# A change to a kernel

A Trainium2 kernel in raw Bass. Each change is traced through the code before it is run; then its result is given, and at the end why.

## The inputs

From the reference program:

~~~python
kernel_name = 'mk_adaln_ffn_d1_seqx_r4_5651e8'
_drawn_inputs = setup_inputs
def setup_inputs(seed: int=0):
    np.random.seed(seed)
    _w = jnp.asarray
    def _rec_inputs():
        import jax
        import jax.numpy as jnp
        _rk = jax.random.key(seed)
        x = 7.22e-05 + 1 * jax.random.normal(jax.random.fold_in(_rk, 1), (8, 512, 256), jnp.float32)
        _lenS = 512 - jax.random.randint(jax.random.fold_in(_rk, 7), (8,), 0, max(1, 512 // 4) + 1, jnp.int32)
        _lenS2 = 512 - jax.random.randint(jax.random.fold_in(_rk, 8), (8,), 0, max(1, 512 // 4) + 1, jnp.int32)
        cond_2048 = 0.997298 + 0.498944 * jax.random.normal(jax.random.fold_in(_rk, 11), (8, 512), jnp.float32)
        return (x, cond_2048)
    x, cond_2048 = _rec_inputs()
    def _L0_cond_setup():
        import jax, jax.numpy as jnp
        import numpy as np
        EPS_IN = 1e-05
        EPS_DM = 1e-08
        def _dcoef(weight, style):
            return jax.lax.rsqrt(jnp.einsum('oi,bi->bo', jnp.square(weight), jnp.square(style)) + EPS_DM)
        key = jax.random.key(seed)
        ks = jax.random.split(key, 7)
        B, S, H = (8, 256, 256)
        lim = 1.0 / np.sqrt(H)
        u = lambda k, shp: jax.random.uniform(k, shp, jnp.float32, -lim, lim)
        return {'x': jax.random.normal(ks[0], (B, S, H), jnp.float32), 'q_weight': u(ks[1], (H, H)), 'k_weight': u(ks[2], (H, H)), 'v_weight': u(ks[3], (H, H)), 'w_weight': u(ks[4], (H, H)), 'u_weight': u(ks[5], (H, H)), 'styles': jax.random.normal(ks[6], (B, 2 * H), jnp.float32) * 0.5 + 1.0, 'num_heads': 16}
    _L0_cond_all = _L0_cond_setup()
    _L0_cond_in = {k: v for k, v in _L0_cond_all.items() if k in ('q_weight', 'k_weight', 'v_weight', 'w_weight', 'u_weight')}
    del _L0_cond_all
    def _L0_ffn_setup():
        import jax, jax.numpy as jnp
        import numpy as np
        INT8_MAX = 127.0
        def _absmax_scale(x, axes):
            amax = jnp.max(jnp.abs(x), axis=axes, keepdims=True)
            return jnp.maximum(amax, 1e-12) / INT8_MAX
        key = jax.random.key(seed)
        k1, k2 = jax.random.split(key)
        lhs = jax.random.normal(k1, (4, 2048, 256), dtype=jnp.float32)
        rhs = jax.random.normal(k2, (256, 256), dtype=jnp.float32)
        return {'lhs': lhs, 'rhs': rhs}
    _L0_ffn_all = _L0_ffn_setup()
    _L0_ffn_in = {k: v for k, v in _L0_ffn_all.items() if k in ('rhs',)}
    del _L0_ffn_all
    return {'x': x, 'cond_2048': cond_2048, 'L0_cond_q_weight': _L0_cond_in['q_weight'], 'L0_cond_k_weight': _L0_cond_in['k_weight'], 'L0_cond_v_weight': _L0_cond_in['v_weight'], 'L0_cond_w_weight': _L0_cond_in['w_weight'], 'L0_cond_u_weight': _L0_cond_in['u_weight'], 'L0_ffn_rhs': _L0_ffn_in['rhs']}
def setup_inputs(seed=0):
    import zlib
    import numpy as np
    out = dict(_drawn_inputs(seed))
    spreads = {}
    factors = {}
    for name, (base, spread) in spreads.items():
        noise = np.random.default_rng([zlib.crc32(name.encode()), seed]).standard_normal(out[name].shape)
        drawn = base * np.exp(spread * noise) if base else spread * noise
        out[name] = jnp.asarray(drawn.astype(out[name].dtype))
    for name, factor in factors.items():
        out[name] = (out[name] * factor).astype(out[name].dtype)
    return out
~~~

## The kernel

This version passes the check below. Parts that the changes do not touch are left out, as marked.

~~~python
from contextlib import ExitStack
import concourse.bass as bass
from concourse import mybir
F32 = mybir.dt.float32
F32R = mybir.dt.float32r
BF16 = mybir.dt.bfloat16
I32 = mybir.dt.int32
ALU = mybir.AluOpType
ACT = mybir.ActivationFunctionType
AX = mybir.AxisListType
P = 128
INT8_MAX = 127.0
BF16_ONES = 0x803F80 / 2.0 ** 23
MAGIC = 1.5 * 2.0 ** 23
EPS_NORM, EPS_DEMOD, EPS_AMAX = 1e-5, 1e-8, 1e-12
SAFE_SCORE = 60.0
Q_PARTS = (0, 0, 0, 1, 1, 2)
K_PARTS = (2, 0, 1, 1, 0, 0)
UPPER_BITS = -4096
PART_PRODUCTS = ((0, 0), (0, 1), (1, 0))
WQ, WK, WV, WW, WU = range(5)
class Tally:
    def __init__(self, sem):
        self.sem, self.base, self.count = sem, 0, 0
    def value(self):
        return self.base + self.count
    def loop(self, index, per_turn):
        self.start, self.per_turn = self.value(), per_turn
        self.base, self.count = index * per_turn + self.start, 0
    def end_loop(self, turns):
        assert self.count == self.per_turn, (self.count, self.per_turn)
        self.base, self.count = self.start + turns * self.per_turn, 0
def adaln_ffn_kernel(nc, x, cond, wq, wk, wv, ww, wu, rhs, out):
    B, S, H = x.shape
    NH, D = 16, H // 16
    KT = S // P
    HC = H // P
    G = NH // 4
    HG = P // D
    NB = len(Q_PARTS)
    BIAS = NB * D
    ROWS = BIAS + 3
    DV = 32
    ROUNDS = G * KT
    UNITS = 2 * ROUNDS
    SETUP_USES, ROW_USES, RHS_USES, A_USES, Z_USES = 7, 2, 3, 12, 12
    STEP_USES = A_USES + Z_USES
    NW = 3
    M_USES = NH * KT + 1
    STACK = 2 * NB * 16
    no_shift_dram = nc.dram_tensor("no_shift_dram", (3, NH, S), BF16).ap()
    rows_dram = nc.dram_tensor("rows_dram", (B, 3, H), F32).ap()
    ctx = ExitStack()
    with ctx:
        def sb(name, shape, dt=F32):
            return ctx.enter_context(nc.sbuf_tensor(name, shape, dt))
        def sem(name):
            return ctx.enter_context(nc.semaphore(name))
# ... lines 59 to 119 left out
        o_t2 = sb("o_t2", [P, HC, S])
# ... lines 121 to 126 left out
        y_qt = sb("y_qt", [P, HC, S], BF16)
        res = rest[:, 2:4, :].rearrange("p n t -> p (n t)").rearrange("p (k h) -> p k h", k=KT)
        x_res = sb("x_res", [P, KT, H])
        scores = ctx.enter_context(nc.psum_tensor("scores", [P, 4, S], F32))
        o_acc = ctx.enter_context(nc.psum_tensor("o_acc", [P, S], F32))
        work = ctx.enter_context(nc.psum_tensor("work", [P, NW, S], F32))
# ... lines 133 to 142 left out
        work_ready, work_freed = sem("work_ready"), sem("work_freed")
# ... lines 144 to 152 left out
        on_ready, ot_ready, yq_ready, yqt_ready = sem("on_ready"), sem("ot_ready"), sem("yq_ready"), sem("yqt_ready")
# ... lines 154 to 156 left out
        FULL = ([("on", q) for q in range(KT)] + [("ot", i) for i in range(2)] + [("xt", c) for c in range(HC)]
# ... lines 158 to 160 left out
        A_KINDS = ("xt", "fold", "q", "k", "bound", "v")
        assert len(FULL) == STEP_USES + ROW_USES + RHS_USES
        def uses(has_a, has_z, prologue=False):
            def kept(kind):
                own = {"rows": prologue, "rhs": not prologue and not has_z}
                return own[kind] if kind in own else has_a if kind in A_KINDS else has_z
            return {u: n for n, u in enumerate([u for u in FULL if kept(u[0])])}
        def uses_before(t):
            return t * STEP_USES + (FIRST_STEP + A_USES + RHS_USES - STEP_USES)
        FIRST_STEP = SETUP_USES + A_USES + ROW_USES
        PAIRS = (B - 2) // 2
        def run_steps(eng, step, tally=None, per_turn=0):
            step(None, 0, has_a=True, has_z=False, base=SETUP_USES, bank=SETUP_USES, prologue=True)
            step(0, 0, has_a=True, has_z=False, base=FIRST_STEP, bank=FIRST_STEP)
            with eng.Fori(0, PAIRS) as pair:
                if tally is not None:
                    tally.loop(pair, per_turn)
                for odd in range(2):
                    t = pair * 2 + (1 + odd)
                    step(t, (1 + odd) % 2, has_a=True, has_z=True, base=uses_before(t), bank=uses_before(1 + odd))
            if tally is not None:
                tally.end_loop(PAIRS)
            step(B - 1, (B - 1) % 2, has_a=False, has_z=True, base=uses_before(B - 1), bank=uses_before(B - 1))
        LAST_Z = uses_before(B - 1) + Z_USES
        block = ctx.enter_context(nc.Block())
        @block.sync
        def _(sp):
            def load_x(a):
                sp.dma_start(x_sb[:, :, :], x[a].rearrange("(k p) h -> p k h", p=P)).then_inc(x_loaded, 16)
                sp.dma_start(rows[:, 0, :], cond[a, 0:H].partition_broadcast(P)).then_inc(style_loaded, 16)
            def load_rows(a):
                sp.dma_start(rows[:, 1:4, :], rows_dram[a].partition_broadcast(P)).then_inc(rows_loaded, 16)
# ... lines 193 to 204 left out
            def wait(semaphore, value):
                sp.wait_ge(semaphore, value)
                sp.sem_inc(spare, 1)
            def step(t, par, has_a, has_z, base, bank, prologue=False):
                a = 0 if prologue else t + 1
                pa = 0 if prologue else 1 - par
# ... lines 211 to 257 left out
        def _(pool):
# ... lines 259 to 274 left out
            def demodulation():
# ... lines 276 to 298 left out
                pool.wait_ge(cols_ready, 2)
            def step(t, par, has_a, has_z, base, bank, prologue=False):
                at = uses(has_a, has_z, prologue)
                a = 0 if prologue else t + 1
                pa = 0 if prologue else 1 - par
                if has_a:
# ... lines 305 to 325 left out
                    if has_z:
                        pool.wait_ge(work_ready, base + (at[("y", 1)] + 1))
                    pool.wait_ge(rows_loaded, a * 16 + 16)
                    for c in range(HC):
# ... lines 330 to 334 left out
            def add_residual(z):
                pool.wait_ge(res_loaded, z * 16 + 16)
                for i in range(2):
                    two = slice(2 * i, 2 * i + 2)
                    pool.wait_ge(res_ready, z * 2 + (i + 1))
                    nc.gpsimd.tensor_tensor(res[:, two, :], res[:, two, :], x_res[:, two, :], ALU.add
                                            ).then_inc(res_added, 1)
            def store(z):
                pool.wait_ge(res_added, z * 2 + 4)
                pool.sem_inc(spare, 1)
                nc.gpsimd.dma_start(out[z].rearrange("(k p) h -> p k h", p=P), res[:, :, :]).then_inc(pool_stored, 16)
            run_steps(pool, step)
            add_residual(B - 1)
        @block.scalar
        def _(act):
            act.dma_start(cond_nat, cond[:, :]).then_inc(cond_loaded, 16)
            for m, w in ((WK, wk), (WW, ww)):
                act.dma_start(w_nat[:, m, :, :], w.rearrange("(c p) i -> p c i", p=P)).then_inc(w_loaded[m], 16)
            act.dma_start(rhs_nat[:, :, :], rhs.rearrange("(c p) o -> p c o", p=P)).then_inc(rhs_loaded, 16)
            for m in range(5):
                act.wait_ge(wt_ready, m + 1)
                nc.scalar.activation(w_sq[:, m, :, :], w_t[m], ACT.Square).then_inc(w_sq_ready, 1)
            act.wait_ge(demod_summed, 1)
            nc.scalar.activation(demod[:, :, :], demod_sum[:, :, :], ACT.Sqrt).then_inc(root_ready, 1)
            def high_part(a, n, base, bank, at, prologue):
                use = at[("k" if n % 2 else "q", n // 2)]
                act.wait_ge(work_ready, base + (use + 1))
                if n % 2 == 0:
                    act.wait_ge(col_ready, a + 1)
                if not prologue:
                    act.wait_ge(stack_loaded[n // 2], a * STACK)
                scale = col_now[:, n // 2:n // 2 + 1] if n % 2 == 0 else 1.0
                nc.scalar.activation(parts[:, n, 0, :], work[:, (bank + use) % NW, :], ACT.Copy,
                                     scale=scale).then_inc(hi_ready, 1)
            def save_o(t, g):
                act.wait_ge(pv_done, t * ROUNDS + KT * (g + 1))
                nc.scalar.activation(o_t[:, g, :], o_acc[:, :], ACT.Copy).then_inc(o_saved, 1)
            def step(t, par, has_a, has_z, base, bank, prologue=False):
                at = uses(has_a, has_z, prologue)
                if prologue:
                    for n in range(4):
                        high_part(0, n, base, bank, at, True)
                    return
                for r in range(ROUNDS):
                    for u in (2 * r, 2 * r + 1):
                        act.wait_ge(st_ready, t * UNITS + (u + 1))
                        if u % 2 == 0 and (r >= 2 or has_z):
                            act.wait_ge(pv_done, t * ROUNDS + (r - 1))
                        pair = 2 * (u % 2)
                        nc.scalar.activation(probs[:, r % 2, pair:pair + 2, :], scores[:, pair:pair + 2, :],
                                             ACT.Exp).then_inc(exp_done, 1)
                    if r % KT == 0 and r > 0:
                        save_o(t, r // KT - 1)
                    if r == 0 and has_z:
                        save_o(t - 1, G - 1)
                    if has_a and 7 <= r <= 10:
                        high_part(t + 1, r - 7, base, bank, at, False)
            run_steps(act, step)
            save_o(B - 1, G - 1)
        @block.vector
        def _(dve):
            chain = Tally(dve_step)
            def link(instruction):
                instruction.then_inc(dve_step, 1)
                chain.count += 1
                dve.wait_ge(dve_step, chain.value())
            def use_wait(n):
                dve.wait_ge(work_ready, n + 1)
            def bank_of(n):
                return work[:, n % NW, :]
            def split(hi, lo, value):
                top = upper[:, :] if len(hi.shape) == 2 else upper[:, :].rearrange("p (c o) -> p c o", c=HC)
                link(nc.vector.tensor_scalar(top.bitcast(I32), value.bitcast(I32), UPPER_BITS, None, ALU.bitwise_and))
                nc.vector.tensor_copy(hi, top)
                link(nc.vector.tensor_tensor(lo, value, top, ALU.subtract))
            def modulate(a):
                dve.wait_ge(x_loaded, a * 16 + 16)
                dve.wait_ge(style_loaded, a * 16 + 16)
                link(nc.vector.tensor_tensor(x_sb[:, :, :], x_sb[:, :, :],
                                             rows[:, 0, :].unsqueeze(1).broadcast_to([P, KT, H]), ALU.mult))
            def measure():
                for k in range(KT):
                    last = nc.vector.bn_stats(stats[:, k, :], x_sb[:, k, :])
                link(last)
                dve.sem_inc(spare, 1)
                for k in range(KT):
                    last = nc.vector.bn_aggr(mv[:, k, :], stats[:, k, :])
                link(last)
                nc.vector.tensor_scalar(var_eps[:, :], mv[:, :, 1], EPS_NORM, None, ALU.add).then_inc(var_ready, 1)
            def normalise_x(a):
                dve.wait_ge(rstd_ready, a + 1)
                for k in range(KT):
                    last = nc.vector.tensor_scalar(x_sb[:, k, :], x_sb[:, k, :], mv[:, k, 0:1], rstd[:, k:k + 1],
                                                   ALU.subtract, ALU.mult)
                last.then_inc(xn_ready, 1)
            def demodulation_rows(ready):
                link(nc.vector.tensor_copy(demod_rows[:, 0:2, :],
                                           ready("rows", 0)[0:B, :].rearrange("b (m o) -> b m o", m=2)))
                dve.sem_inc(work_freed, 1)
                link(nc.vector.tensor_copy(demod_rows[:, 2, :], ready("rows", 1)[0:B, 0:H]))
                dve.sem_inc(work_freed, 1)
                dve.sem_inc(demod_rows_ready, 1)
            def right_operand(ready):
                link(nc.vector.tensor_copy(rhs_t[:, :, :], ready("rhs", 0).rearrange("p (c k) -> p c k", c=HC)))
                dve.sem_inc(work_freed, 1)
                link(nc.vector.tensor_reduce(rhs_amax[:, :], rhs_t[:, :, :], AX.X, ALU.max, apply_absolute_value=True))
                link(nc.vector.tensor_scalar(rhs_scale[:, :], rhs_amax[:, :], EPS_AMAX, 1.0 / INT8_MAX, ALU.max, ALU.mult))
                link(nc.vector.reciprocal(rhs_inv[:, :], rhs_scale[:, :]))
                for c in range(HC):
                    link(nc.vector.tensor_scalar(rhs_t[:, c, :], rhs_t[:, c, :], rhs_inv[:, c:c + 1], -INT8_MAX,
                                                 ALU.mult, ALU.max))
                link(nc.vector.tensor_scalar(rhs_t[:, :, :], rhs_t[:, :, :], INT8_MAX, MAGIC, ALU.min, ALU.add))
                dve.wait_ge(const_ready, 2)
                for c in range(HC):
                    last = nc.vector.tensor_scalar(rhs_diag[:, c, :], ident[:, :], rhs_scale[:, c:c + 1], None, ALU.mult)
                last.then_inc(rhs_ready, 1)
                nc.vector.tensor_scalar(rhs_q[:, :, :], ready("rhs", 1).rearrange("p (c o) -> p c o", c=HC), MAGIC, None,
                                        ALU.subtract).then_inc(work_freed, 1)
                nc.vector.tensor_copy(rhs_scale_row[:, :], ready("rhs", 2)[:, 0:H]).then_inc(work_freed, 1)
            link(nc.vector.memset(head_ones[:, :], 0.0))
            dve.wait_ge(const_ready, 2)
            with nc.allow_low_precision("sums of zeros and one 1"):
                link(nc.vector.tensor_reduce(head_ones[:, 0:HG], ident[:, :].rearrange("p (d h) -> p h d", h=HG), AX.X,
                                             ALU.add))
            use_wait(0)
            link(nc.vector.tensor_copy(cond_t[:, :, :], bank_of(0)[:, 0:2 * HC * B].rearrange("p (c b) -> p c b", b=B)))
            dve.sem_inc(work_freed, 1)
            link(nc.vector.tensor_tensor(cond_sq[:, :, :], cond_t[:, :, :], cond_t[:, :, :], ALU.mult))
            for m in range(5):
                use_wait(1 + m)
                dst = w_t[m].rearrange("p c o -> p (c o)")
                src = bank_of(1 + m)
                if m in (WQ, WK):
                    dst = dst.rearrange("p (k d h) -> p k d h", d=D, h=HG)
                    src = src.rearrange("p (k h d) -> p k d h", d=D, h=HG)
                nc.vector.tensor_copy(dst, src).then_inc(wt_ready, 1)
                dve.wait_ge(wt_ready, m + 1)
                dve.sem_inc(work_freed, 1)
            modulate(0)
            measure()
# ... lines 475 to 477 left out
            link(nc.vector.tensor_scalar(demod_sum[:, :, :],
                                         bank_of(6)[:, 0:5 * HC * B].rearrange("p (c b) -> p c b", b=B),
                                         EPS_DEMOD, None, ALU.add))
            dve.sem_inc(work_freed, 1)
            dve.sem_inc(demod_summed, 1)
            dve.wait_ge(root_ready, 1)
            nc.vector.reciprocal(demod[:, :, :], demod[:, :, :]).then_inc(inverse_ready, 1)
            def step(t, par, has_a, has_z, base, bank, prologue=False):
                at = uses(has_a, has_z, prologue)
                a = 0 if prologue else t + 1
                pa = 0 if prologue else 1 - par
                pz = 1 - par
                def ready(kind, n):
                    use = at[(kind, n)]
                    dve.wait_ge(work_ready, base + (use + 1))
                    return work[:, (bank + use) % NW, :]
                def v_and_skip(k):
                    both = ready("v", k)
                    nc.vector.tensor_tensor(v_aug[:, pa, k, :, 0:D], both[:, 0:H].rearrange("p (h d) -> p h d", d=D),
                                            rows[:, 1, :].rearrange("p (h d) -> p h d", d=D), ALU.mult)
                    nc.vector.tensor_tensor(skip[:, pa, k, :], both[:, H:2 * H], rows[:, 3, :], ALU.mult
                                            ).then_inc(v_ready, 1)
                    dve.wait_ge(v_ready, a * KT + (k + 1))
                    dve.sem_inc(work_freed, 1)
                if has_a and has_z:
                    modulate(a)
                    measure()
                if has_z:
                    z_normalise(ready)
                if has_a and not prologue:
                    normalise_x(a)
                if has_z:
                    z_features(ready)
                if has_a:
                    for c in range(HC):
                        split(x_t[:, 0, c, :], x_t[:, 1, c, :], ready("xt", c))
                        dve.sem_inc(work_freed, 1)
                        dve.sem_inc(xt_ready, 1)
                if not prologue and not has_z:
                    right_operand(ready)
                if prologue:
# ... lines 519 to 524 left out
                if has_a:
# ... lines 526 to 529 left out
                    for n in range(4):
                        g = n // 2
                        if n == 3:
                            bank_fold = ready("fold", 0).rearrange("p (c o) -> p c o", c=HC)
                            split(vs_w[:, 0, :, H:2 * H], vs_w[:, 1, :, H:2 * H], bank_fold)
                            dve.sem_inc(work_freed, 1)
                            dve.sem_inc(fold_ready, 1)
                        bank_qk = ready("k" if n % 2 else "q", g)
                        dve.wait_ge(hi_ready, a * 4 + (n + 1))
                        if n % 2:
                            link(nc.vector.tensor_tensor(rest[:, n, :], bank_qk, parts[:, n, 0, :], ALU.subtract))
                        else:
                            dve.wait_ge(col_ready, a + 1)
                            link(nc.vector.scalar_tensor_tensor(rest[:, n, :], bank_qk, col_now[:, g:g + 1],
                                                                parts[:, n, 0, :], ALU.mult, ALU.subtract))
                        dve.sem_inc(work_freed, 1)
                        nc.vector.tensor_copy(parts[:, n, 1, :], rest[:, n, :]).then_inc(mid_ready, 1)
                        last = nc.vector.tensor_tensor(squares[:, n, :], parts[:, n, 0, :], parts[:, n, 0, :], ALU.mult)
                    last.then_inc(squares_ready, 1)
                    dve.wait_ge(rows_loaded, a * 16 + 16)
                    v_and_skip(0)
                    ready_bound = at[("bound", 0)]
                    norms = work[:, (bank + ready_bound) % NW, :]
                    dve.wait_ge(norms_summed, a + 1)
                    nc.vector.reduce_max(norm_max[:, :], norms, AX.X).then_inc(norms_ready, 1)
                    link(nc.vector.tensor_copy(norm_row[:, :], ready("bound", 0)[0:1, 0:P]))
                    dve.sem_inc(work_freed, 1)
                    by_group = norm_row[:, :].rearrange("o (g w) -> o g w", g=HC)
                    link(nc.vector.tensor_tensor(norm_prod[:, :, :], by_group[:, :, 0:HG], by_group[:, :, 32:32 + HG],
                                                 ALU.mult))
                    link(nc.vector.tensor_reduce(bound[:, :], norm_prod[:, :, :], AX.XY, ALU.max))
                    if not prologue:
                        dve.wait_ge(m_ready, a * M_USES)
                        dve.wait_ge(shift_loaded, a * 48)
                    nc.vector.tensor_scalar(flag[:, :], bound[:, :], SAFE_SCORE * SAFE_SCORE, None, ALU.is_le
                                            ).then_inc(flag_ready, 1)
                    for k in range(1, KT):
                        v_and_skip(k)
                    if prologue:
                        modulate(1)
                        measure()
                    row_shift(a)
                if has_z:
                    if has_a:
                        dve.wait_ge(low_ready, a * 4 + 4)
                    z_product(t - 1, ready)
            def row_shift(a):
                dve.wait_ge(flag_ready, a + 1)
                dve.sem_inc(spare, 1)
                small = dve.value_load(flag[0:1, 0:1], min_val=0, max_val=1)
                with dve.If(small == 1):
                    dve.sem_inc(m_freed, M_USES)
                with dve.Else():
                    for k in range(KT):
                        for h in range(NH):
                            n = k * NH + h
                            dve.wait_ge(m_ready, a * M_USES + (n + 1))
                            nc.vector.reduce_max(row_max[:, k, h:h + 1], work[:, n % NW, :], AX.X).then_inc(m_freed, 1)
                    dve.wait_ge(m_ready, a * M_USES + M_USES)
                    m_t = work[0:NH, 0, :]
                    nc.vector.tensor_scalar(shift[:, 0, :], m_t, -1.0, None, ALU.mult)
                    dve.drain()
                    nc.vector.scalar_tensor_tensor(shift_rest[:, :], m_t, -1.0, shift[:, 0, :], ALU.mult, ALU.subtract)
                    dve.drain()
                    nc.vector.tensor_copy(shift[:, 1, :], shift_rest[:, :])
                    dve.drain()
                    nc.vector.tensor_tensor(shift[:, 2, :], shift_rest[:, :], shift[:, 1, :], ALU.subtract
                                            ).then_inc(m_freed, 1)
                    dve.wait_ge(m_freed, a * M_USES + M_USES)
                    dve.sem_inc(spare, 1)
                dve.sem_inc(shift_ready, 1)
            def z_normalise(ready):
                for q in range(KT):
                    o = ready("on", q).rearrange("p (h e) -> p h e", e=DV)
                    link(nc.vector.reciprocal(inv_den[:, q, :], o[:, :, D]))
                    link(nc.vector.tensor_tensor(o_nat[:, q, :].rearrange("p (h d) -> p h d", d=D), o[:, :, 0:D],
                                                 inv_den[:, q, :].unsqueeze(2).broadcast_to([P, NH, D]), ALU.mult))
                    dve.sem_inc(on_ready, 1)
                    dve.sem_inc(work_freed, 1)
            def z_features(ready):
                for i in range(2):
                    link(nc.vector.tensor_copy(o_t2[:, :, 2 * i * P:2 * (i + 1) * P],
                                               ready("ot", i).rearrange("p (c t) -> p c t", c=HC)))
                    dve.sem_inc(ot_ready, 1)
                    dve.sem_inc(work_freed, 1)
            def z_quantise(ready, pz):
                for i in range(2):
                    two = slice(2 * i, 2 * i + 2)
                    y = y_q[:, two, :]
                    link(nc.vector.tensor_tensor(y, ready("y", i).rearrange("p (k o) -> p k o", k=2),
                                                 skip[:, pz, two, :], ALU.add))
                    dve.sem_inc(work_freed, 1)
                    link(nc.vector.tensor_reduce(amax[:, two], y, AX.X, ALU.max, apply_absolute_value=True))
                    link(nc.vector.tensor_scalar(y_scale[:, two], amax[:, two], EPS_AMAX, 1.0 / INT8_MAX,
                                                 ALU.max, ALU.mult))
                    link(nc.vector.reciprocal(y_inv[:, two], y_scale[:, two]))
                    for k in range(2):
                        last = nc.vector.tensor_scalar(y_q[:, 2 * i + k, :], y[:, k, :],
                                                       y_inv[:, 2 * i + k:2 * i + k + 1], -INT8_MAX,
                                                       ALU.mult, ALU.max)
                    link(last)
                    nc.vector.tensor_scalar(y_q[:, two, :], y_q[:, two, :], INT8_MAX, MAGIC, ALU.min, ALU.add
                                            ).then_inc(yq_ready, 1)
            def z_product(z, ready):
                for i in range(2):
                    link(nc.vector.tensor_scalar(y_qt[:, :, 2 * i * P:2 * (i + 1) * P],
                                                 ready("yqt", i).rearrange("p (c t) -> p c t", c=HC), MAGIC, None,
                                                 ALU.subtract))
                    dve.sem_inc(yqt_ready, 1)
                    dve.sem_inc(work_freed, 1)
                dve.wait_ge(pool_stored, z * 16 + 16)
                for i in range(2):
                    bank = ready("ffn", i)
                    for k in range(2):
                        q = 2 * i + k
                        last = nc.vector.scalar_tensor_tensor(res[:, q, :], bank[:, k * H:(k + 1) * H],
                                                              y_scale[:, q:q + 1], rhs_scale_row[:, :],
                                                              ALU.mult, ALU.mult)
                    link(last)
                    dve.sem_inc(work_freed, 1)
                    dve.sem_inc(res_ready, 1)
            run_steps(dve, step, chain, DVE_LINKS)
            at = uses(False, True)
            def ready(kind, n):
                use = at[(kind, n)]
                dve.wait_ge(work_ready, LAST_Z + use + 1)
                return work[:, (LAST_Z + use) % NW, :]
            z_normalise(ready)
            z_features(ready)
            z_quantise(ready, (B - 1) % 2)
            z_product(B - 1, ready)
        @block.tensor
        def _(pe):
            def transpose(dst, src, rows=P):
                return nc.tensor.transpose(dst, src, ident[0:rows, 0:rows])
            def claim(n):
                if n >= NW:
                    pe.wait_ge(work_freed, n - NW + 1)
                return work[:, n % NW, :]
            pe.wait_ge(const_ready, 2)
            pe.wait_ge(cond_loaded, 16)
            bank = claim(0)
            for c in range(2 * HC):
                last = transpose(bank[:, c * B:(c + 1) * B], cond_nat[:, c * P:(c + 1) * P], rows=B)
            last.then_inc(work_ready, 1)
            for m in range(5):
                pe.wait_ge(w_loaded[m], 16)
                bank = claim(1 + m)
                for oc in range(HC):
                    for c in range(HC):
                        last = transpose(bank[:, c * H + oc * P:c * H + (oc + 1) * P],
                                         w_nat[:, m, oc, c * P:(c + 1) * P])
                last.then_inc(work_ready, 1)
            bank = claim(6)
            for m in range(5):
                pe.wait_ge(w_sq_ready, m + 1)
                style = 0 if m <= WV else HC
                for g in range(HC):
                    for c in range(HC):
                        last = nc.tensor.matmul(bank[:, (m * HC + g) * B:(m * HC + g + 1) * B],
                                                w_sq[:, m, c, g * P:(g + 1) * P], cond_sq[:, style + c, :],
                                                start=(c == 0), stop=(c == HC - 1))
            last.then_inc(work_ready, 1)
            def keep_clock():
                for _ in range(4):
                    nc.tensor.matmul(scores[:, 0, 0:P], ones[:, :], ident[:, :], start=True, stop=True)
            def step(t, par, has_a, has_z, base, bank, prologue=False):
                at = uses(has_a, has_z, prologue)
                a = 0 if prologue else t + 1
                pa = 0 if prologue else 1 - par
                def claimed(kind, n):
                    use = at[(kind, n)]
                    pe.wait_ge(work_freed, base + (use - NW + 1))
                    return work[:, (bank + use) % NW, :]
                fills = {}
                if has_z:
                    fills |= z_fills(t - 1, 1 - par, claimed)
                if has_a:
                    fills |= a_fills(a, pa, claimed, base + (at[("v", KT - 1)] + 1), prologue)
                if prologue:
                    demodulation_rows(claimed, fills)
                    for r in sorted(fills):
                        fills[r]()
                    return
                if not has_z:
                    fills[2] = fills.pop(4)
                    fills |= right_operand_fills(claimed)
                for r in range(ROUNDS):
                    scores_of(t, par, r, has_z)
                    if r > 0:
                        values_of(t, par, r - 1, has_z)
                    elif has_z:
                        values_of(t - 1, 1 - par, ROUNDS - 1, True)
                    if r in fills:
                        fills[r]()
            def demodulation_rows(claimed, fills):
                fills.pop(4)()
                pe.wait_ge(demod_ready, 1)
                for n, ms in enumerate(((WV, WW), (WU,))):
                    bank = claimed("rows", n)
                    for i, m in enumerate(ms):
                        for g in range(HC):
                            last = transpose(bank[0:B, i * H + g * P:i * H + (g + 1) * P], demod[:, m * HC + g, :])
                    last.then_inc(work_ready, 1)
                keep_clock()
            def right_operand_fills(claimed):
                def features_on_free():
                    pe.wait_ge(rhs_loaded, 16)
                    bank = claimed("rhs", 0)
                    for kc in range(HC):
                        for c in range(HC):
                            last = transpose(bank[:, c * H + kc * P:c * H + (kc + 1) * P],
                                             rhs_nat[:, kc, c * P:(c + 1) * P])
                    last.then_inc(work_ready, 1)
                def rounded_back():
                    pe.wait_ge(rhs_ready, 1)
                    bank = claimed("rhs", 1)
                    for c in range(HC):
                        for kc in range(HC):
                            last = transpose(bank[:, kc * H + c * P:kc * H + (c + 1) * P],
                                             rhs_t[:, c, kc * P:(kc + 1) * P])
                    last.then_inc(work_ready, 1)
                    bank = claimed("rhs", 2)
                    for c in range(HC):
                        last = nc.tensor.matmul(bank[:, c * P:(c + 1) * P], ones[:, :], rhs_diag[:, c, :],
                                                start=True, stop=True)
                    last.then_inc(work_ready, 1)
                return {3: features_on_free, 6: rounded_back}
            def scores_of(t, par, r, later):
                g, kt = r // KT, r % KT
# ... lines 760 to 763 left out
                for u in (2 * r, 2 * r + 1):
                    if later or u >= 2:
                        pe.wait_ge(exp_done, t * UNITS + (u - 1))
                    for i in range(2):
                        j = 2 * (u % 2) + i
                        h = 4 * g + j
                        last = nc.tensor.matmul(scores[:, j, :], k_stack[0:ROWS, par, h, kt * P:(kt + 1) * P],
                                                q_stack[0:ROWS, par, h, :], start=True, stop=True)
                    last.then_inc(st_ready, 1)
            def values_of(t, par, r, later):
                g, kt = r // KT, r % KT
                if r == 0:
                    pe.wait_ge(v_ready, t * KT + KT)
                if kt == 0 and (later or g > 0):
                    pe.wait_ge(o_saved, t * G + g)
                pe.wait_ge(exp_done, t * UNITS + 2 * (r + 1))
                for j in range(4):
                    last = nc.tensor.matmul(o_acc[DV * j:DV * (j + 1), :], v_aug[:, par, kt, 4 * g + j, :],
                                            probs[:, r % 2, j, :], start=(kt == 0), stop=(kt == KT - 1))
                last.then_inc(pv_done, 1)
            def a_fills(a, pa, claimed, uses_done, prologue):
                def x_transposed():
                    pe.wait_ge(xn_ready, a + 1)
                    for c in range(HC):
                        bank = claimed("xt", c)
                        for k in range(KT):
                            last = transpose(bank[:, k * P:(k + 1) * P], x_sb[:, k, c * P:(c + 1) * P])
                        last.then_inc(work_ready, 1)
                def projected(kind, g):
                    if kind == "q" and g == 0:
                        pe.wait_ge(xt_ready, a * 2 + 2)
                    bank = claimed(kind, g)
                    if prologue and kind == "k" and g == 0:
                        pe.wait_ge(k_split, 1)
                    m = WQ if kind == "q" else WK
                    operands = [(qk_w[:, i, m, c, g * P:(g + 1) * P], x_t[:, j, c, :])
                                for c in range(HC) for i, j in PART_PRODUCTS]
                    for n, (lhs, right) in enumerate(operands):
                        last = nc.tensor.matmul(bank, lhs, right, start=(n == 0), stop=(n == len(operands) - 1))
                    last.then_inc(work_ready, 1)
                def skip_matrix():
                    pe.wait_ge(wvs_ready, a + 1)
                    bank = claimed("fold", 0)
                    for hc in range(HC):
                        for c in range(HC):
                            last = nc.tensor.matmul(bank[:, hc * H:(hc + 1) * H], wv_scaled[:, c, hc * P:(hc + 1) * P],
                                                    w_t[WU][:, c, :], start=(c == 0), stop=(c == HC - 1))
                    last.then_inc(work_ready, 1)
                def values(k, done=True):
                    if k == 0:
                        pe.wait_ge(fold_ready, a + 1)
                    bank = claimed("v", k)
                    operands = [(x_t[:, i, c, k * P:(k + 1) * P], vs_w[:, j, c, :])
                                for c in range(HC) for i, j in PART_PRODUCTS]
                    for n, (lhs, right) in enumerate(operands):
                        last = nc.tensor.matmul(bank, lhs, right, start=(n == 0), stop=(n == len(operands) - 1))
                    if done:
                        last.then_inc(work_ready, 1)
                def norms_and_values():
                    pe.wait_ge(squares_ready, a + 1)
                    norms = claimed("bound", 0)
                    for n in range(4):
                        last = nc.tensor.matmul(norms[32 * n:32 * (n + 1), :], head_ones[:, :], squares[:, n, :],
                                                start=True, stop=True)
                    last.then_inc(norms_summed, 1)
                    values(1, done=False)
                    pe.wait_ge(norms_ready, a + 1)
                    last = transpose(norms[0:1, 0:P], norm_max[:, :])
                    last.then_inc(work_ready, 2)
                def values_and_maxima():
                    values(2)
                    values(3)
                    row_maxima(a, pa, uses_done)
                return {4: x_transposed, 7: lambda: projected("q", 0), 8: lambda: projected("k", 0),
                        9: lambda: projected("q", 1), 10: lambda: [skip_matrix(), projected("k", 1)],
                        11: lambda: values(0), 12: norms_and_values, 13: values_and_maxima}
            def row_maxima(a, pa, uses_done):
                pe.wait_ge(flag_ready, a + 1)
# ... lines 842 to 845 left out
                with pe.Else():
                    pe.wait_ge(work_freed, uses_done)
                    for g in range(HC):
                        pe.wait_ge(stack_loaded[g], a * STACK + STACK)
                    for k in range(KT):
                        for h in range(NH):
                            n = k * NH + h
                            if n >= NW:
                                pe.wait_ge(m_freed, a * M_USES + (n - NW + 1))
                            nc.tensor.matmul(work[:, n % NW, :], q_stack[0:BIAS, pa, h, k * P:(k + 1) * P],
                                             k_stack[0:BIAS, pa, h, :], start=True, stop=True).then_inc(m_ready, 1)
                    pe.wait_ge(m_freed, a * M_USES + (M_USES - 1))
                    for k in range(KT):
                        last = transpose(work[0:NH, 0, k * P:(k + 1) * P], row_max[:, k, :])
                    last.then_inc(m_ready, 1)
                    pe.wait_ge(m_freed, a * M_USES + M_USES)
                pe.nop()
            def z_fills(z, pz, claimed):
                def transpose_pair(bank, src, i):
                    for c in range(HC):
                        for k in range(2):
                            last = transpose(bank[:, (2 * c + k) * P:(2 * c + k + 1) * P],
                                             src[:, 2 * i + k, c * P:(c + 1) * P])
                    last.then_inc(work_ready, 1)
                def to_natural(q):
                    if q == 0:
                        pe.wait_ge(o_saved, z * G + G)
                    bank = claimed("on", q)
                    for g in range(G):
                        last = transpose(bank[:, g * P:(g + 1) * P], o_t[:, g, q * P:(q + 1) * P])
                    last.then_inc(work_ready, 1)
                def to_features():
                    for i in range(2):
                        pe.wait_ge(on_ready, z * KT + 2 * (i + 1))
                        transpose_pair(claimed("ot", i), o_nat, i)
                def projected(i):
                    pe.wait_ge(ot_ready, z * 2 + (i + 1))
                    if i == 0:
                        pe.wait_ge(wd_ready, z + 1)
                    bank = claimed("y", i)
                    for k in range(2):
                        tok = slice((2 * i + k) * P, (2 * i + k + 1) * P)
                        operands = [(o_t2[:, c, tok], w_demod[:, pz, c, :]) for c in range(HC)]
                        for n, (lhs, right) in enumerate(operands):
                            last = nc.tensor.matmul(bank[:, k * H:(k + 1) * H], lhs, right, start=(n == 0),
                                                    stop=(n == len(operands) - 1))
                    last.then_inc(work_ready, 1)
                def quantised_transposed():
                    for i in range(2):
                        pe.wait_ge(yq_ready, z * 2 + (i + 1))
                        transpose_pair(claimed("yqt", i), y_q, i)
                def int_product(i):
                    pe.wait_ge(yqt_ready, z * 2 + (i + 1))
                    bank = claimed("ffn", i)
                    for k in range(2):
                        tok = slice((2 * i + k) * P, (2 * i + k + 1) * P)
                        for c in range(HC):
                            last = nc.tensor.matmul(bank[:, k * H:(k + 1) * H], y_qt[:, c, tok], rhs_q[:, c, :],
                                                    start=(c == 0), stop=(c == HC - 1))
                    last.then_inc(work_ready, 1)
                def pair(f, i, j):
                    def both():
                        f(i)
                        f(j)
                    return both
                return {1: pair(to_natural, 0, 1), 2: pair(to_natural, 2, 3), 3: to_features,
                        5: lambda: projected(0), 6: lambda: projected(1), 14: quantised_transposed,
                        15: pair(int_product, 0, 1)}
            run_steps(pe, step)
            values_of(B - 1, (B - 1) % 2, ROUNDS - 1, True)
            at = uses(False, True)
            fills = z_fills(B - 1, (B - 1) % 2, lambda kind, n: claim(LAST_Z + at[(kind, n)]))
            for r in sorted(fills):
                fills[r]()
DVE_LINKS = 80
_INS = ['x', 'cond_2048', 'L0_cond_q_weight', 'L0_cond_k_weight', 'L0_cond_v_weight', 'L0_cond_w_weight',
        'L0_cond_u_weight', 'L0_ffn_rhs']
def kernel(**inputs):
    import numpy as _np
    import concourse.bacc as _bacc
    from concourse import mybir as _mybir
    from concourse.bass_utils import run_bass_kernel_spmd as _run
    nc = _bacc.Bacc("TRN2", target_bir_lowering=False, num_devices=1)
    arrays, args = {}, []
    for name in _INS:
        a = _np.ascontiguousarray(inputs[name])
        arrays[f"in_{name}_dram"] = a
        args.append(nc.dram_tensor(f"in_{name}_dram", a.shape, _mybir.dt.from_np(a.dtype), kind="ExternalInput").ap())
    shape = inputs['x'].shape
    o = nc.dram_tensor("out_0_dram", shape, _mybir.dt.float32, kind="ExternalOutput").ap()
    adaln_ffn_kernel(nc, *args, o)
    r = _run(nc, [arrays], core_ids=[0])
    return r.results[0]["out_0_dram"]
~~~

## The check

Each version is built for the chip and then run in the instruction-level simulator with its race detector on. The run must end, and the outputs must be finite and agree with the reference within bounds. A version can fail by a data race, a semaphore race, a deadlock, NaN or inf, wrong values, a read of memory that it has not written, or a refusal by the build. The simulator fills memory that was never written with NaN and refuses most reads of bytes that still belong to an earlier tile.

## Change 1, to the kernel above

~~~diff
--- before.py
+++ after.py
@@ -391,6 +391,16 @@
                         high_part(t + 1, r - 7, base, bank, at, False)
             run_steps(act, step)
             save_o(B - 1, G - 1)
+            at = uses(False, True)
+            for kind, dst, done, bias in (("ot", o_t2, ot_ready, 0.0), ("yqt", y_qt, yqt_ready, -MAGIC)):
+                for i in range(2):
+                    use = LAST_Z + at[(kind, i)]
+                    act.wait_ge(work_ready, use + 1)
+                    nc.scalar.activation(dst[:, :, 2 * i * P:2 * (i + 1) * P],
+                                         work[:, use % NW, :].rearrange("p (c t) -> p c t", c=HC), ACT.Copy,
+                                         bias=bias).then_inc(done, 1)
+                    act.wait_ge(done, (B - 1) * 2 + (i + 1))
+                    act.sem_inc(work_freed, 1)
         @block.vector
         def _(dve):
             chain = Tally(dve_step)
@@ -572,6 +582,7 @@
                 if has_z:
                     if has_a:
                         dve.wait_ge(low_ready, a * 4 + 4)
+                    z_integers(ready)
                     z_product(t - 1, ready)
             def row_shift(a):
                 dve.wait_ge(flag_ready, a + 1)
@@ -630,13 +641,14 @@
                     link(last)
                     nc.vector.tensor_scalar(y_q[:, two, :], y_q[:, two, :], INT8_MAX, MAGIC, ALU.min, ALU.add
                                             ).then_inc(yq_ready, 1)
-            def z_product(z, ready):
+            def z_integers(ready):
                 for i in range(2):
                     link(nc.vector.tensor_scalar(y_qt[:, :, 2 * i * P:2 * (i + 1) * P],
                                                  ready("yqt", i).rearrange("p (c t) -> p c t", c=HC), MAGIC, None,
                                                  ALU.subtract))
                     dve.sem_inc(yqt_ready, 1)
                     dve.sem_inc(work_freed, 1)
+            def z_product(z, ready):
                 dve.wait_ge(pool_stored, z * 16 + 16)
                 for i in range(2):
                     bank = ready("ffn", i)
@@ -655,7 +667,6 @@
                 dve.wait_ge(work_ready, LAST_Z + use + 1)
                 return work[:, (LAST_Z + use) % NW, :]
             z_normalise(ready)
-            z_features(ready)
             z_quantise(ready, (B - 1) % 2)
             z_product(B - 1, ready)
         @block.tensor
~~~

### Trace

1. The diff, hunk by hunk.
 - Scalar tail: after `save_o(B - 1, G - 1)`, four activations copy `ot` 0, 1 from `work` to `o_t2` and `yqt` 0, 1 to `y_qt` (bias `-MAGIC`). They increment `ot_ready` or `yqt_ready`, and then `work_freed`.
 - Vector `step`: `z_integers(ready)` is called before `z_product`.
 - Vector: the `yqt` loop of `z_product` becomes `z_integers`.
 - Vector tail: `z_features(ready)` goes, and `z_integers` is not called there.

2. Numbers for the tail. `FIRST_STEP` = 7 + 12 + 2 = 21. `uses_before(7)` = 7·24 + (21 + 12 + 3 − 24) = 180, so `LAST_Z` = 192, and 192 % 3 = 0. `FULL` begins with `on` 0..3 and `ot` 0..1. The four remaining kinds of 2+2+2 uses bring Z_USES to 12. Part of the list is left out, but the tensor engine runs y, yqt, ffn in that order, and claims must follow the bank rotation. Hence on = 192..195 (banks 0, 1, 2, 0), ot = 196, 197 (banks 1, 2), y = 198, 199 (0, 1), yqt = 200, 201 (2, 0), ffn = 202, 203 (1, 2).

3. Is the new activation legal? It reads PSUM and writes SBUF, with immediate scale and bias. The Trainium skill states that an ACTIVATE computes func(scale·in + bias) with a single-rounding multiply-add and takes immediates. For `yqt` the input is MAGIC + n with |n| ≤ 127, so adding −MAGIC gives n exactly, and bf16 `y_qt` holds it. The source view `p (c t)` has c = 2 and t = 256, and the destination `dst[:, :, 2iP:2(i+1)P]` is 2 × 256. The shapes agree.

4. Does the loop count of the vector chain change? Within a step, `z_integers` keeps the same two `link` calls and `z_product` its own two, so 80 per turn stands. The tail runs after `end_loop`, where no assertion follows, and `chain.value()` counts only links that are issued. Nothing breaks here.

5. Do all tail operands have a writer before their first read? `o_t2` is read by `projected(i)` after `ot_ready >= z*2 + i + 1`, with z = 7, so 15 and 16. The vector engine supplied 14 over z = 0..6, and the scalar engine now supplies the last two at completion of each activation. `y_qt` is the same with `yqt_ready` at 15 and 16. Older readers of both buffers are tensor matmuls of z = 6, in order before the transposes whose `work_ready` values the scalar engine awaits (197, 198, then 201, 202). The write-after-read is closed by that chain.

6. Deadlock? The scalar engine issues `save_o(7, 3)` first, which `to_natural(0)` needs through `o_saved`. It then waits for ot 0. The tensor engine needs `on_ready` from the vector engine, whose `z_normalise` does not depend on ot. `z_quantise` waits for y, which needs only `ot_ready` and frees. Total frees reach the needed values, so every wait can be met.

7. Which increments feed `work_freed`? In the printed code the vector engine makes every one: `dve.sem_inc(work_freed, 1)` and two `.then_inc(work_freed, 1)`. Its queue releases uses one after another, so value n means that use n − 1 is released. The hunk adds a second incrementer, `act.sem_inc(work_freed, 1)`. Are the two engines' frees ordered against each other?

8. First trips. on 0 and on 1 are claimed at `work_freed` 190 and 191, on 2 at 192, on 3 at 193. No scalar free can have happened, because ot 0 has not been written. ot 0 waits `on_ready >= 30` and `work_freed >= 194`; those are the vector frees of on 0 and on 1. After its transposes the scalar engine copies ot 0 and increments `work_freed`. That needs nothing of on 2 or on 3 being released on the vector engine, which may still be running reciprocal and multiply for them. So from 194 on, the increments for on 2, on 3 and ot 0 come from two engines with no order between them.

9. Middle trip, ot 1: `pe.wait_ge(on_ready, 32)` and then `work_freed >= 195`. The increment of `on_ready` for q = 3 follows the free of on 2 in the vector queue, so on 2 is already counted and 195 is guaranteed. This wait has settled before it is reached, though ot 0's increment can also have raised the value.

10. y 0 (use 198, bank 0): `ot_ready >= 15`, then `work_freed >= 196`, meant to stand for the release of on 3. In `z_normalise` the vector engine issues `on_ready` first and `work_freed` second, so `on_ready` = 32 does not include on 3's free. Known to be in are on 0, on 1, on 2, which is 195. The fourth increment may be the vector engine's for on 3 or the scalar engine's for ot 0: the scalar engine waits only for its own `ot_ready` before incrementing. Either can arrive first, so the wait at 196 is met by different increments.

11. Does that also corrupt bytes? Bank 0's last reader is the multiply of on 3, and its `link` finishes before `on_ready` reaches 32, which the tensor engine awaited before ot 1. The data therefore stay ordered. Bank 1 for y 1 was read by the ot 0 activation, finished at `ot_ready` 15. Bank 2 for yqt 0 was read by ot 1, finished at `ot_ready` 16, awaited by y 1. No data race or bank overlap follows, only ambiguity of the count.

12. Last trips. yqt 1 (201) waits `work_freed >= 199`, and `yq_ready` = 16 has followed the vector frees of y 0 and y 1. The scalar free of ot 1 comes after its own `ot_ready` increment, so the vector frees of y 0 and y 1 may precede or follow it. ffn 0 (202) waits for 200, which the scalar free of yqt 0 may help to meet. The same mixing recurs, and the banks are protected by `yq_ready` and `yqt_ready`.

13. Weighing. Arithmetic, data order and progress hold. The fault is that `work_freed` is raised by two unordered engines while the tensor engine waits on intermediate values; 196 can be reached by either on 3's or ot 0's increment. That ambiguity exists in the dependency graph on every schedule, and the race detector is expected to report it as a semaphore race. What remains for a pass is that the detector might accept it because the bytes are ordered through other semaphores.

Verdict before the run: it fails with a semaphore race (chance of passing: 16 in 100).

### Result

The version failed with a semaphore race.

~~~text
SemaphoreRace: PE (I-6072) waits for semaphore $129 work_freed >= 196, which can be met by Activation (I-1404) (incremented it to 196) and also by DVE (I-3443) (incremented it to 197): on hardware the wait may pass after either.
~~~

## Trying a fix

Step 10 found this fault. PE's wait for `work_freed >= 196`, the claim of y 0, should count DVE's release of on 3, but Activation's unordered release of ot 0 can stand in. The patch puts at each handover between engines, in both directions, a wait for the earlier releases.

~~~diff
--- before.py
+++ after.py
@@ -401,4 +401,5 @@
                                          bias=bias).then_inc(done, 1)
                     act.wait_ge(done, (B - 1) * 2 + (i + 1))
+                    act.wait_ge(work_freed, use)
                     act.sem_inc(work_freed, 1)
         @block.vector
@@ -668,5 +669,7 @@
                 return work[:, (LAST_Z + use) % NW, :]
             z_normalise(ready)
+            dve.wait_ge(work_freed, LAST_Z + at[("ot", 1)] + 1)
             z_quantise(ready, (B - 1) % 2)
+            dve.wait_ge(work_freed, LAST_Z + at[("yqt", 1)] + 1)
             z_product(B - 1, ready)
         @block.tensor
~~~

The releases now form one order: on by DVE to 196, ot by Activation to 198, y by DVE to 200, yqt by Activation to 202, ffn by DVE. Every uncounted increment follows the counted ones. The new waits could deadlock, but each needs only earlier uses, whose producers do not depend on the waiting engine's later work. A fault hidden in left-out lines or in the activations' values remains possible. Chance of passing: 88 in 100.

The patched version passed the check.

The pass confirms that one fixed order of the releases satisfies the detector; the patched version was not run on a chip. The patch cures the count and keeps both scalar copies, but it over-orders. To keep that one order, the vector wait for 198 is needed only before y 0's release, yet it holds back all of `z_quantise`. Before `z_product` 201 would do instead of 202. The scalar waits for ot 1 and yqt 1 ask for counts already reached in that queue. No wait was tested alone.

## Why change 1 failed

The rule is that, where the increments which the waiting engine already knows to be in do not reach the value, an increment which the wait did not count but which can stand in for a counted one must be ordered after the wait or after the increments that it counted.

In the passing kernel all printed releases of `work_freed` come from the vector queue, so its values count uses in order. Change 1 takes the tail's ot and yqt releases out of that queue, and nothing puts them back in line.

By the code a chip would keep correct bytes: bank 0's reader has finished by `on_ready` 32, bank 1's by `ot_ready` 15, so an early pass harms nothing (not run).

The trace in hindsight. The forecast of the trace was right, and step 10 decided it with the very wait and value of the message.

Step 2 is false in "four remaining kinds": three remain, y, yqt and ffn. Its use order rested on left-out lines of `FULL`; the 196 supports y 0 = 198.

Step 12 is loose in "The same mixing recurs". At yqt 1, `yq_ready` 16 settles six vector releases and `ot_ready` 16 settles ot 0's, so 192 + 7 = 199 is already there. At ffn 0, `yqt_ready` 15 settles ot 1's too: 200, without yqt 0's release. At both the order of the releases is open, but neither wait can pass early. At ffn 1, `yqt_ready` 16 settles yqt 0's too, so 201 is already there. One wait that the step omits can be met by either engine: y 1 at 197, where 196 is guaranteed and on 3's release or ot 1's may come next. The patched version orders all these releases as well.

Step 6 is false in "only `ot_ready` and frees": `projected(0)` also waits for `wd_ready`, which no hunk touches.

The result settles step 13's doubt: ordered bytes do not satisfy the detector.

To carry over. When a change lets a second engine increment a counting semaphore that one queue alone used to raise, list for each later wait whose value is not already known to be in the increments that it counts, and check that every other one that can stand in for them is ordered after the wait or after those.
